# A change to a kernel

A Trainium2 kernel in raw Bass. Each change is traced through the code before it is run; then its result is given, and at the end why.

## The kernel

This version passes the check below. Parts that the changes do not touch are left out, as marked.

~~~python
from contextlib import ExitStack
import concourse.bass as bass
from concourse import mybir
F32 = mybir.dt.float32
F32R = mybir.dt.float32r
F16 = mybir.dt.float16
BF16 = mybir.dt.bfloat16
I32 = mybir.dt.int32
ALU = mybir.AluOpType
ACT = mybir.ActivationFunctionType
AX = mybir.AxisListType
HEADS = 16
DK = 8
EPS = 1e-5
GH = 4
TERMS = 3
ROWS = TERMS * GH * DK
VW = 27
def at(eng, sem, value):
    if not isinstance(value, int) or value > 0:
        eng.wait_ge(sem, value)
def flamingo(nc, x, ctx_in, g_xattn, g_ffn, Wq, bq, Wk, bk, Wv, bv, Wo, bo, Wg, bg, W1, b1, W2, b2, out, STAGE=9):
    B, T, D = x.shape
    KV, DC = ctx_in.shape[1:]
    NG = HEADS // GH
    CB = 4
    LOADS = 8
    XB = B // LOADS
    GW = GH * KV
    HALF = HEADS // 2
    SCALE = float(1.0 / (DK ** 0.5))
    E, _, F = W1.shape
    FC = F // 128
    TILE = 256
    SUB = TILE // 128
    TILES = 2 * B * T // TILE + E
    O_B1 = F
    O_W2 = F + FC
    O_B2 = O_W2 + FC * D
    BUNDLE = O_B2 + D
    es = ExitStack()
    with es:
        routed = nc.dram_tensor("routed", (TILES * TILE, D), F32, kind="Internal").ap()
        expert_out = nc.dram_tensor("expert_out", (TILES * TILE, D), F32, kind="Internal").ap()
        def sb(name, shape, dt=F32):
            return es.enter_context(nc.sbuf_tensor(name, shape, dt))
        def ps(name, shape, dt=F32):
            return es.enter_context(nc.psum_tensor(name, shape, dt))
        def sem(name):
            return es.enter_context(nc.semaphore(name))
        ident = sb("ident", [128, 128])
# ... lines 52 to 60 left out
        xs = sb("xs", [T, B, D])
        mean = sb("mean", [T, B, 2])
        rstd = sb("rstd", [T, B])
        shift = sb("shift", [T, B])
        half_power = sb("half_power", [T, B])
        early_ctx = sb("early_ctx", [128, B * KV])
# ... lines 67 to 75 left out
        xn = sb("xn", [T, 2, D])
# ... lines 77 to 82 left out
        early_p = sb("early_p", [128, 2 * HEADS * T])
# ... lines 84 to 94 left out
        before = sb("before", [T, T], BF16)
# ... lines 96 to 101 left out
        weight = sb("weight", [T, B, 2])
# ... lines 103 to 105 left out
        slots = sb("slots", [T, B, 2], I32)
        ntile = sb("ntile", [T, E])
        ntile_i = sb("ntile_i", [T, E], I32)
        cum = sb("cum", [T, 2, E])
        first_row = sb("first_row", [T, E])
        tile_no = sb("tile_no", [1, TILES])
        reached = sb("reached", [1, TILES, E - 1])
        tile_f = sb("tile_f", [1, TILES])
        tile_expert = sb("tile_expert", [1, TILES], I32)
        zeros = sb("zeros", [128, SUB * D])
        slot_now = sb("slot_now", [T, 2, 2], I32)
        def part(space, start, *dims):
            size = 1
            for d in dims:
                size *= d
            view = space[:, start:start + size]
            if len(dims) == 2:
                return view.rearrange("p (a b) -> p a b", b=dims[1])
            return view.rearrange("p (a b c) -> p a b c", b=dims[1], c=dims[2])
        wbuf = part(early_ctx, 0, 2, BUNDLE)
        hT = part(early_ctx, 2 * BUNDLE, 2, FC, TILE)
        xg = part(early_p, 0, 2, SUB, D)
        xgT = part(early_p, 2 * TILE, 2, TILE)
        yb = part(early_p, 4 * TILE, 2, SUB, D)
        picked = part(early_p, 6 * TILE, 2, 2, D)
        result = part(early_p, 8 * TILE, 2, D)
        s_ps = ps("s_ps", [T, 2, 512])
        st_ps = ps("st_ps", [128, 2, 2, 512])
        av_ps = ps("av_ps", [T, 512])
        misc_ps = ps("misc_ps", [128, 512])
        const_made = sem("const_made")
        weights_in = sem("weights_in")
# ... lines 138 to 173 left out
        x2_done = sem("x2_done")
        xbo_done = sem("xbo_done")
        stored = sem("stored")
        chain = sem("chain")
        pool_passed = sem("pool_passed")
        dve_passed = sem("dve_passed")
        zeros_made = sem("zeros_made")
        wg_in = sem("wg_in")
        experts_in = sem("experts_in")
        stat2 = sem("stat2")
        rstd2 = sem("rstd2")
        xn2_done = sem("xn2_done")
        xn2T_ps = sem("xn2T_ps")
# ... lines 187 to 193 left out
        row_done = sem("row_done")
        scattered = [sem(f"scattered{u}") for u in range(2)]
        cleared = sem("cleared")
# ... lines 197 to 200 left out
        xgT_sb = sem("xgT_sb")
        h_ps = sem("h_ps")
        h_sb = sem("h_sb")
        y_ps = sem("y_ps")
        y_done = sem("y_done")
        y_out = [sem(f"y_out{u}") for u in range(2)]
        slot_done = sem("slot_done")
        gathered = [sem(f"gathered{u}") for u in range(2)]
        res_chain = sem("res_chain")
        res_done = sem("res_done")
        res_out = [sem(f"res_out{u}") for u in range(2)]
        block = es.enter_context(nc.Block())
        STATS_DONE = B // 4 * 9
        KEYS_CLEAR = 6 + 2 * TERMS
        ALL_CONSTS = 13 + 2 * TERMS + 3
        LAST = 6
        def steps(eng, step):
            for k in range(LAST):
                step(k, k % 2)
            with eng.Fori(0, (B - LAST) // 2) as i:
                for u in range(2):
                    step(i * 2 + (LAST + u), u)
            for k in range(B, B + LAST):
                step(k, k % 2)
        def tile_steps(eng, step):
            for k in range(4):
                step(k, k % 2)
            with eng.Fori(0, (TILES - 4) // 2) as i:
                for u in range(2):
                    step(i * 2 + (4 + u), u)
            for k in range(TILES, TILES + 2):
                step(k, k % 2)
        def has_tile(k, lag):
            return not isinstance(k, int) or 0 <= k - lag < TILES
        def has(k, lag):
            return not isinstance(k, int) or 0 <= k - lag < B
        @block.sync
        def _(sp):
            def load_ctx(c, u):
                if isinstance(c, int):
                    at(sp, const_made, 3)
                else:
                    sp.wait_ge(ctxT_ps, c - 1)
                src = ctx_in[c * CB:(c + 1) * CB] if isinstance(c, int) else ctx_in[bass.ds(c * CB, CB)]
                sp.dma_start(ctx_rows[:, u, :, 0:DC], src.rearrange("b p d -> p b d")).then_inc(ctx_in_u[u], 16)
# ... lines 246 to 255 left out
            for u in range(2):
                load_ctx(u, u)
            sp.wait_ge(const_made, KEYS_CLEAR)
            for t in range(TERMS):
                sp.dma_start(wk3[DC:DC + 1, :, 32 * t:32 * t + 32],
                             bk.rearrange("(a g i) -> a g i", a=1, g=NG)).then_inc(weights_in, 16)
            for n in range(LOADS):
                sp.dma_start(xs[:, n * XB:(n + 1) * XB, :],
                             x[n * XB:(n + 1) * XB].rearrange("b p d -> p b d")).then_inc(x_in[n], 16)
            with sp.Fori(0, B // CB // 2 - 1) as i:
                for u in range(2):
                    load_ctx(i * 2 + (u + 2), u)
            sp.wait_ge(zeros_made, 1)
            sp.dma_start(routed.rearrange("(i p s) d -> p i (s d)", p=128, s=SUB),
                         zeros[:, :].unsqueeze(1).broadcast_to([128, TILES, SUB * D])).then_inc(cleared, 16)
            if STAGE == 1:
                sp.wait_ge(x2_done, B)
                sp.dma_start(out.rearrange("b p d -> p b d"), xs[:, :, :]).then_inc(stored, 16)
                sp.wait_ge(stored, 16)
            sp.wait_ge(av_done, 2 * B)
            view = experts
# ... lines 277 to 280 left out
            for c in range(FC):
                sp.dma_start(view[:, :, O_W2 + c * D:O_W2 + (c + 1) * D],
                             W2[:, c * 128:(c + 1) * 128, :].rearrange("e p d -> p e d")).then_inc(experts_in, 16)
            sp.dma_start(view[:, :, O_B2:BUNDLE], b2.partition_broadcast(128)).then_inc(experts_in, 16)
            for u in range(2):
                sp.wait_ge(scattered[u], 16 * B)
            def load_tile(i, u):
                if not isinstance(i, int):
                    sp.wait_ge(xgT_ps, i - 1)
                sp.dma_start(xg[:, u], routed[bass.ds(i * TILE, TILE), :].rearrange("(p s) d -> p s d", s=SUB)).then_inc(xg_in[u], 16)
            for u in range(2):
                load_tile(u, u)
            with sp.Fori(0, TILES // 2 - 1) as i:
                for u in range(2):
                    load_tile(i * 2 + (u + 2), u)
            with sp.Fori(0, B // 2) as i:
                for u in range(2):
                    b = i * 2 + u
                    sp.wait_ge(res_done, b + 1)
                    sp.dma_start(out[bass.ds(b, 1)].rearrange("a p d -> p (a d)"), result[:, u, :]).then_inc(res_out[u], 16)
            for u in range(2):
                sp.wait_ge(res_out[u], 16 * (B // 2))
        WEIGHT_LOADS = 16 * (4 * TERMS + 2)
        @block.gpsimd
        def _(pool):
            made = [0]
            def make(instruction):
                made[0] += 1
                instruction.then_inc(const_made, 1)
                pool.wait_ge(const_made, made[0])
            make(nc.gpsimd.memset(ident[:, :], 0.0))
            make(nc.gpsimd.affine_select(out=ident[:, :], in_=ident[:, :], compare_op=ALU.not_equal, fill=1.0,
# ... lines 313 to 327 left out
            make(nc.gpsimd.affine_select(out=before[:, :], in_=ones[:, :], compare_op=ALU.is_gt, fill=0.0,
                                         base=0, pattern=[[1, T]], channel_multiplier=-1))
            make(nc.gpsimd.iota(rank_e[:, :], pattern=[[-1, E]], base=E, channel_multiplier=0,
                                allow_small_or_imprecise_dtypes=True))
            make(nc.gpsimd.iota(tile_no[:, :], pattern=[[1, TILES]], base=0, channel_multiplier=0,
                                allow_small_or_imprecise_dtypes=True))
            nc.gpsimd.memset(zeros[:, :], 0.0).then_inc(zeros_made, 1)
            vv = vparts.rearrange("p b (h c) -> p (b h) c", c=VW)
            make(nc.gpsimd.memset(vv[:, :, DK:DK + 1], 1.0))
            make(nc.gpsimd.memset(vv[:, :, 2 * DK + 1:2 * DK + 2], 0.0))
            make(nc.gpsimd.memset(vv[:, :, 3 * DK + 2:3 * DK + 3], 0.0))
            pool.wait_ge(mean_done, B // 4 * 9 + 1)
            nc.gpsimd.tensor_tensor(rstd[:, :], rstd[:, :], half_power[:, :], ALU.pow).then_inc(rstd_done, 1)
            def step(k, u):
                if has(k, 1):
                    b = k - 1
                    pool.wait_ge(xn_done, k)
                    pool.wait_ge(km_done, k)
                    if isinstance(k, int) and k == 1:
                        pool.wait_ge(bo_scaled, 1)
                    nc.gpsimd.tensor_tensor(xs[:, b, :], xs[:, b, :], bo_rows[:, :], ALU.add).then_inc(xbo_done, 1)
                    v = 1 - u
                    pool.wait_ge(qh_done, k)
                    pool.wait_ge(xbo_done, k)
                    rows = qst[32:64, v]
                    nc.gpsimd.tensor_tensor(rows, qb[32:64, :, :], rows.bitcast(F32), ALU.subtract).then_inc(q_done, 1)
                if has(k, 0):
                    pool.wait_ge(k_done, k + 1)
                    at(pool, q_done, k)
                    at(pool, st_done, 2 * k - 2)
                    nc.gpsimd.tensor_tensor(
                        km[0:ROWS, u], kst[:, u].bitcast(F32).unsqueeze(2).broadcast_to([ROWS, NG, GH, KV]),
                        headmask[:, :].unsqueeze(1).unsqueeze(3).broadcast_to([ROWS, NG, GH, KV]),
                        ALU.mult).then_inc(km_done, 1)
            steps(pool, step)
            pool.wait_ge(stat2, B // 4 * 9 + 1)
            nc.gpsimd.tensor_tensor(rstd[:, :], rstd[:, :], half_power[:, :], ALU.pow).then_inc(rstd2, 1)
            pool.wait_ge(cleared, 16)
            with pool.Fori(0, B // 2) as i:
                for u in range(2):
                    b = i * 2 + u
                    pool.wait_ge(row_done, b * 2 + 2)
                    nc.gpsimd.sem_inc(pool_passed)
                    for c in range(2):
                        nc.gpsimd.indirect_dma_start(
                            out=routed, out_offset=bass.IndirectOffsetOnAxis(ap=slot_now[:, u, c:c + 1], axis=0),
                            in_=xn[:, u, :], in_offset=None).then_inc(scattered[u], 16)
            def store_y(i, u):
                pool.wait_ge(y_done, i + 1)
                pool.dma_start(expert_out[bass.ds(i * TILE, TILE), :].rearrange("(p s) d -> p s d", s=SUB),
                               yb[:, u]).then_inc(y_out[u], 16)
            with pool.Fori(0, TILES // 2) as i:
                for u in range(2):
                    store_y(i * 2 + u, u)
            for u in range(2):
                pool.wait_ge(y_out[u], 16 * (TILES // 2))
            with pool.Fori(0, B // 2) as i:
                for u in range(2):
                    b = i * 2 + u
                    pool.wait_ge(slot_done, b + 1)
                    nc.gpsimd.sem_inc(pool_passed)
                    for c in range(2):
                        nc.gpsimd.indirect_dma_start(
                            out=picked[:, u, c, :], out_offset=None, in_=expert_out,
                            in_offset=bass.IndirectOffsetOnAxis(ap=slot_now[:, u, c:c + 1], axis=0)).then_inc(gathered[u], 16)
        @block.scalar
        def _(act):
            act.dma_start(wg[:, :], Wg).then_inc(wg_in, 16)
            act.dma_start(bg_rows[:, :], bg.partition_broadcast(T)).then_inc(wg_in, 16)
            act.dma_start(wo[:, :], Wo).then_inc(gates_done, 16)
            act.dma_start(bo_rows[:, :], bo.partition_broadcast(T)).then_inc(gates_done, 16)
# ... lines 399 to 404 left out
            nc.scalar.activation(bo_rows[:, :], bo_rows[:, :], ACT.Copy, scale=gate[:, 0:1]).then_inc(bo_scaled, 1)
            act.wait_ge(const_made, 2)
            nc.scalar.activation(neg_ident[:, :], ident[:, :], ACT.Copy, scale=-1.0).then_inc(wo_scaled, 1)
            with act.Fori(0, B // CB // 2) as i:
                for u in range(2):
# ... lines 410 to 412 left out
                    nc.scalar.activation(ctxT_now[:, u, :], src, ACT.Copy).then_inc(ctxT_sb, 1)
                    nc.scalar.activation(ctxT[0:DC + 1, bass.ds(c * (CB * KV), CB * KV)], src, ACT.Copy).then_inc(ctxT_sb, 1)
                    act.wait_ge(v_ps, c + 1)
                    nc.scalar.activation(
# ... lines 417 to 419 left out
            def step(k, u):
                def exp(half, dst, done):
                    nc.scalar.activation(dst[:, u, half * HALF:(half + 1) * HALF, :],
                                         st_ps[0:KV, half, :, :].rearrange("p a (h q) -> p (a h) q", q=T),
                                         ACT.Exp, scale=SCALE).then_inc(done, 1)
                if has(k, 5):
                    v = 1 - u
                    act.wait_ge(ccT_ps, k - 4)
                    at(act, proj_done, k - 5)
                    nc.scalar.activation(ccT[:, v, :], misc_ps[:, 0:T], ACT.Copy).then_inc(ccT_sb, 1)
                if has(k, 0):
                    at(act, xnT_ps, k - 1)
                    one = (lambda t: t[:, k:k + 1] if isinstance(k, int) else t[:, bass.ds(k, 1)])
                    nc.scalar.activation(xn[:, u, :], xs[:, k, :], ACT.Identity, bias=one(shift),
                                         scale=one(rstd)).then_inc(xn_done, 1)
                if has(k, 2):
                    act.wait_ge(st_done, 2 * k - 3)
# ... lines 437 to 446 left out
                if has(k, 0):
                    act.wait_ge(xnT_ps, k + 1)
                    at(act, q_ps, k - 1)
                    nc.scalar.activation(xnT[:, u, :], misc_ps[:, 0:T], ACT.Copy).then_inc(xnT_sb, 1)
                if has(k, 2):
                    act.wait_ge(st_done, 2 * k - 2)
# ... lines 453 to 460 left out
            with act.Fori(0, B // 2) as i:
                for u in range(2):
                    b = i * 2 + u
                    act.wait_ge(xn2T_ps, b + 1)
                    nc.scalar.activation(xnT[:, u, :], misc_ps[:, 0:T], ACT.Copy).then_inc(xn2T_sb, 1)
            act.wait_ge(logits_done, 1)
            nc.scalar.activation(probs[:, :, :], logits[:, :, :], ACT.Exp).then_inc(gate_exp, 1)
            def hidden(i, u):
                act.wait_ge(h_ps, i + 1)
                act.wait_ge(w1_done, i + 1)
                if not isinstance(i, int):
                    act.wait_ge(y_ps, i - 1)
                for c in range(FC):
                    nc.scalar.activation(hT[:, u, c, :], st_ps[:, u, c // 2, (c % 2) * TILE:(c % 2 + 1) * TILE],
                                         ACT.Gelu_apprx_tanh, bias=wbuf[:, u, O_B1 + c:O_B1 + c + 1]).then_inc(h_sb, 1)
            for u in range(2):
                hidden(u, u)
            with act.Fori(0, TILES // 2 - 1) as i:
                for u in range(2):
                    hidden(i * 2 + (u + 2), u)
        @block.vector
        def _(dve):
            def statistics(first, count, done):
                with dve.Fori(0, count // 4) as i:
                    for j in range(4):
                        nc.vector.bn_stats(stats[:, j, :], xs[:, i * 4 + (first + j), :]).then_inc(done, 1)
                    for j in range(4):
                        dve.wait_ge(done, i * 9 + (first // 4 * 9 + j + 1))
                        nc.vector.sem_inc(dve_passed)
                        nc.vector.bn_aggr(moments[:, j, :], stats[:, j, :]).then_inc(done, 1)
                    dve.wait_ge(done, i * 9 + (first // 4 * 9 + 8))
                    nc.vector.tensor_copy(mean[:, bass.ds(i * 4 + first, 4), :], moments[:, :, :]).then_inc(done, 1)
                    dve.wait_ge(done, i * 9 + (first // 4 * 9 + 9))
            for n in range(LOADS):
                dve.wait_ge(x_in[n], 16)
                statistics(n * XB, XB, mean_done)
            nc.vector.tensor_scalar(rstd[:, :], mean[:, :, 1], EPS, None, ALU.add).then_inc(mean_done, 1)
            with dve.Fori(0, B // CB // 2) as i:
                for u in range(2):
# ... lines 500 to 503 left out
                    dve.wait_ge(v1_done, c + 1)
                    nc.vector.tensor_tensor(rest, v, parts[:, :, 0:DK], ALU.subtract).then_inc(v_chain, 1)
                    dve.wait_ge(v_chain, c * 3 + 1)
                    nc.vector.tensor_copy(parts[:, :, DK + 1:2 * DK + 1], rest).then_inc(v_chain, 1)
                    dve.wait_ge(v_chain, c * 3 + 2)
                    nc.vector.tensor_tensor(parts[:, :, 2 * DK + 2:3 * DK + 2], rest, parts[:, :, DK + 1:2 * DK + 1],
                                            ALU.subtract).then_inc(v_chain, 1)
            dve.wait_ge(rstd_done, 1)
            nc.vector.scalar_tensor_tensor(out=shift[:, :], in0=mean[:, :, 0], scalar=-1.0, in1=rstd[:, :],
                                           op0=ALU.mult, op1=ALU.mult).then_inc(mean_done, 1)
            dve.wait_ge(weights_in, WEIGHT_LOADS)
            def step(k, u):
                def maxima(g):
                    dve.wait_ge(s_done, 4 * k - 3 + g)
                    if g == 0:
                        at(dve, st_done, 2 * k - 4)
                    nc.vector.tensor_reduce(
                        mx[:, 1 - u, g * GH:(g + 1) * GH],
                        s_ps[:, g % 2, 0:GW].rearrange("p (h k) -> p h k", h=GH), AX.X, ALU.max).then_inc(max_done, 1)
                def low_part(g):
                    v = 1 - u
                    if g % 2 == 0:
                        dve.wait_ge(exp_done, 2 * k - 5 + g // 2)
                        dve.wait_ge(p1_done, 2 * k - 5 + g // 2)
                        at(dve, av_done, 2 * k - 9 + g // 2)
                    hs = slice(g * GH, (g + 1) * GH)
                    nc.vector.tensor_tensor(p2[:, v, hs, :], p32[:, v, hs, :], p1[:, v, hs, :],
                                            ALU.subtract).then_inc(p2_done, 1)
                if has(k, 3):
                    low_part(0)
                if has(k, 5):
                    b = k - 5
                    dve.wait_ge(proj_done, k - 4)
                    dve.wait_ge(xbo_done, k - 4)
                    nc.vector.tensor_tensor(xs[:, b, :], misc_ps[:, 0:D], xs[:, b, :], ALU.add).then_inc(x2_done, 1)
                if has(k, 3):
                    low_part(1)
# ... lines 541 to 578 left out
            def link(instruction):
                made[0] += 1
                instruction.then_inc(chain, 1)
                dve.wait_ge(chain, made[0])
# ... lines 583 to 586 left out
            def norm2(b, u, done):
                nc.vector.tensor_scalar(xn[:, u, :], xs[:, b, :], mean[:, b, 0:1], rstd[:, bass.ds(b, 1)],
                                        ALU.subtract, ALU.mult).then_inc(done, 1)
# ... lines 590 to 621 left out
            nc.vector.tensor_tensor(chosen[:, :, :], onehot[:, :, 0, :], onehot[:, :, 1, :],
                                    ALU.add).then_inc(chosen_done, 1)
            link(nc.vector.tensor_tensor(row_stat[:, :], top[:, :, 0], top[:, :, 1], ALU.add))
            link(nc.vector.tensor_scalar(row_stat[:, :], row_stat[:, :], 1e-8, None, ALU.add))
# ... lines 626 to 670 left out
                                         cum[0:1, c, 0:E - 1].unsqueeze(1).broadcast_to([1, TILES, E - 1]), ALU.is_ge))
            link(nc.vector.tensor_reduce(tile_f[:, :], reached[:, :, :], AX.X, ALU.add))
            nc.vector.tensor_copy(tile_expert[:, :], tile_f[:, :]).then_inc(table_done, 1)
            def dispatch(b, u):
                if not isinstance(b, int):
                    dve.wait_ge(scattered[u], (b - u) * 16)
                norm2(b, u, row_done)
                nc.vector.tensor_copy(slot_now[:, u, :], slots[:, b, :]).then_inc(row_done, 1)
            for u in range(2):
                dispatch(u, u)
            with dve.Fori(0, B // 2 - 1) as i:
                for u in range(2):
                    dispatch(i * 2 + (u + 2), u)
            dve.wait_ge(table_done, 1)
            dve.wait_ge(experts_in, 16 * (2 + 2 * FC))
            def tile_step(k, u):
                if has_tile(k, 0):
                    dve.wait_ge(xgT_ps, k + 1)
                    if has_tile(k, 2):
                        dve.wait_ge(h_ps, k - 1)
                    nc.vector.tensor_copy(xgT[:, u, :], misc_ps[:, 0:TILE]).then_inc(xgT_sb, 1)
                    idx = tile_expert[0:1, k:k + 1] if isinstance(k, int) else tile_expert[0:1, bass.ds(k, 1)]
                    e = dve.value_load(idx, min_val=0, max_val=E - 1)
                    if has_tile(k, 2):
                        dve.wait_ge(h_sb, (k - 1) * FC)
                    nc.vector.tensor_copy(wbuf[:, u, 0:O_W2], arena[:, bass.ds(e * BUNDLE, O_W2)]).then_inc(w1_done, 1)
                if has_tile(k, 2):
                    dve.wait_ge(y_ps, k - 1)
                    if has_tile(k, 4):
                        dve.wait_ge(y_out[u], (k - u) * 8 - 16)
                    nc.vector.tensor_tensor(yb[:, u], s_ps[:, u, 0:TILE].rearrange("p (s d) -> p s d", s=SUB),
                                            wbuf[:, u, O_B2:BUNDLE].unsqueeze(1).broadcast_to([128, SUB, D]), ALU.add).then_inc(y_done, 1)
                if has_tile(k, 0):
                    if has_tile(k, 2):
                        dve.wait_ge(y_done, k - 1)
                    nc.vector.tensor_copy(wbuf[:, u, O_W2:BUNDLE],
                                          arena[:, bass.ds(e * BUNDLE + O_W2, BUNDLE - O_W2)]).then_inc(w2_done, 1)
            tile_steps(dve, tile_step)
            def place_of(b, u):
                nc.vector.tensor_copy(slot_now[:, u, :], slots[:, b, :]).then_inc(slot_done, 1)
            def finish(b, u, later):
                dve.wait_ge(gathered[u], (b - u) * 16 + 32)
                if later:
                    dve.wait_ge(res_out[u], (b - u) * 8)
                nc.vector.scalar_tensor_tensor(out=result[:, u, :], in0=picked[:, u, 0, :],
                                               scalar=weight[:, b, 0:1], in1=xs[:, b, :],
                                               op0=ALU.mult, op1=ALU.add).then_inc(res_chain, 1)
                dve.wait_ge(res_chain, b + 1)
                nc.vector.scalar_tensor_tensor(out=result[:, u, :], in0=picked[:, u, 1, :],
                                               scalar=weight[:, b, 1:2], in1=result[:, u, :],
                                               op0=ALU.mult, op1=ALU.add).then_inc(res_done, 1)
            for u in range(2):
                dve.wait_ge(scattered[u], 16 * B)
            for u in range(2):
                place_of(u, u)
            for u in range(2):
                finish(u, u, False)
                place_of(u + 2, u)
            with dve.Fori(0, B // 2 - 2) as i:
                for u in range(2):
                    b = i * 2 + (u + 2)
                    finish(b, u, True)
                    place_of(b + 2, u)
            for u in range(2):
                finish(B - 2 + u, u, True)
        @block.tensor
        def _(pe):
            pe.wait_ge(const_made, ALL_CONSTS)
            pe.wait_ge(weights_in, WEIGHT_LOADS)
            pe.wait_ge(wo_scaled, 2)
            def values(c, u):
                first = isinstance(c, int)
                pe.wait_ge(ctx_in_u[u], 16 if first else (c - u) * 8 + 16)
                dst = misc_ps if u == 0 else av_ps
                for j in range(CB):
                    last = nc.tensor.transpose(dst[0:DC + 1, j * KV:(j + 1) * KV], ctx_rows[:, u, j, :],
                                               ident[0:KV, 0:KV])
                last.then_inc(ctxT_ps, 1)
                pe.wait_ge(ctxT_sb, c * 2 + 2)
                if not first:
                    pe.wait_ge(v_chain, c * 3 - 5)
                for j in range(CB):
                    last = nc.tensor.matmul(st_ps[0:KV, u, 0, j * D:(j + 1) * D],
                                            ctxT_now[:, u, j * KV:(j + 1) * KV], wv[:, :], start=True, stop=True)
                last.then_inc(v_ps, 1)
            for u in range(2):
                values(u, u)
# ... lines 758 to 760 left out
            def step(k, u):
                def scores_t(half):
                    if half == 0:
                        pe.wait_ge(max_done, 4 * k - 4)
                    at(pe, p1_done, 2 * k - 5 + half)
                    for n in range(HALF):
                        h = half * HALF + n
                        dst = st_ps[0:KV, half, n // GH, (n % GH) * T:(n % GH + 1) * T]
                        nc.tensor.matmul(dst, km[:, u, h // GH, h % GH, :], qst[:, u, h // GH, :],
                                         start=True, stop=False)
                        last = nc.tensor.matmul(dst, mx[:, u, h:h + 1].broadcast_to([T, KV]), neg_ident[:, :],
                                                start=False, stop=True)
                    last.then_inc(st_done, 1)
                def scores(g):
                    v = 1 - u
                    if g == 0:
                        pe.wait_ge(q_done, k)
                        pe.wait_ge(km_done, k)
                    at(pe, max_done, 4 * k - 5 + g)
                    nc.tensor.matmul(s_ps[:, g % 2, 0:GW], qst[:, v, g, :],
                                     km[:, v, g].rearrange("p h k -> p (h k)"),
                                     start=True, stop=True).then_inc(s_done, 1)
                def weighted(half):
                    b = k - 4
                    if half == 0:
                        pe.wait_ge(p2_done, 4 * k - 12)
                        at(pe, osum_done, k - 4)
                    for h in range(half * HALF, (half + 1) * HALF):
                        nc.tensor.matmul(av_ps[:, h * VW:(h + 1) * VW], p1[:, u, h, :],
                                         vparts[:, b, h * VW:(h + 1) * VW], start=True, stop=False)
                        last = nc.tensor.matmul(av_ps[:, h * VW + DK + 1:(h + 1) * VW], p2[:, u, h, :],
                                                vparts[:, b, h * VW:h * VW + 2 * DK + 2], start=False, stop=True)
                    last.then_inc(av_done, 1)
# ... lines 794 to 803 left out
                if has(k, 5):
                    pe.wait_ge(ccT_sb, k - 4)
                    nc.tensor.matmul(misc_ps[:, 0:D], ccT[:, 1 - u, :], wo[:, :], start=True, stop=True).then_inc(proj_done, 1)
                if has(k, 2):
                    scores_t(0)
                if has(k, 0):
# ... lines 810 to 813 left out
                    for g in range(NG):
                        last = nc.tensor.matmul(misc_ps[0:ROWS, g * KV:(g + 1) * KV], wk3[:, g, :],
                                                ctxT[:, bass.ds(k * KV, KV)], start=True, stop=True)
                    last.then_inc(k_ps, 1)
                if has(k, 4):
                    weighted(1)
                if has(k, 2):
                    scores_t(1)
                if has(k, 0):
                    pe.wait_ge(xn_done, k + 1)
                    pe.wait_ge(k_done, k + 1)
                    nc.tensor.transpose(misc_ps[:, 0:T], xn[:, u, :], ident[:, :]).then_inc(xnT_ps, 1)
                if has(k, 1):
                    scores(0)
                    scores(1)
                if has(k, 0):
                    pe.wait_ge(xnT_sb, k + 1)
                    for g in range(NG):
                        last = nc.tensor.matmul(misc_ps[0:ROWS, g * T:(g + 1) * T], wq3[:, g, :], xnT[:, u, :],
                                                start=True, stop=True)
                    last.then_inc(q_ps, 1)
                if has(k, 1):
                    scores(2)
# ... lines 837 to 843 left out
            with pe.Fori(0, B // 2) as i:
                for u in range(2):
                    b = i * 2 + u
                    pe.wait_ge(xn2_done, b + 1)
                    pe.wait_ge(xn2T_sb, b)
                    nc.tensor.transpose(misc_ps[:, 0:T], xn[:, u, :], ident[:, :]).then_inc(xn2T_ps, 1)
                    pe.wait_ge(xn2T_sb, b + 1)
                    nc.tensor.matmul(av_ps[:, bass.ds(b * E, E)], xnT[:, u, :], wg[:, :],
                                     start=True, stop=True).then_inc(gate_done, 1)
            pe.wait_ge(chosen_done, 1)
            pe.wait_ge(max_done, 4 * B)
            rows = chosen[:, :, :].rearrange("p b e -> p (b e)")
            nc.tensor.matmul(s_ps[:, 0, :], ones[:, :], rows, start=True, stop=True).then_inc(count_done, 1)
            nc.tensor.matmul(s_ps[:, 1, :], before[:, :], rows, start=True, stop=True).then_inc(count_done, 1)
            def tile_step(k, u):
                if has_tile(k, 0):
                    pe.wait_ge(xg_in[u], (k // 2) * 16 + 16 if isinstance(k, int) else (k - u) * 8 + 16)
                    at(pe, xgT_sb, k)
                    for s_ in range(SUB):
                        last = nc.tensor.transpose(misc_ps[:, s_ * 128:(s_ + 1) * 128], xg[:, u, s_, :], ident[:, :])
                    last.then_inc(xgT_ps, 1)
                if has_tile(k, 1):
                    v = 1 - u
                    pe.wait_ge(xgT_sb, k)
                    pe.wait_ge(w1_done, k)
                    if has_tile(k, 3):
                        pe.wait_ge(h_sb, (k - 2) * FC)
                    for c in range(FC):
                        last = nc.tensor.matmul(st_ps[:, v, c // 2, (c % 2) * TILE:(c % 2 + 1) * TILE],
                                                wbuf[:, v, c * 128:(c + 1) * 128], xgT[:, v, :], start=True, stop=True)
                    last.then_inc(h_ps, 1)
                if has_tile(k, 2):
                    pe.wait_ge(h_sb, (k - 1) * FC)
                    pe.wait_ge(w2_done, k - 1)
                    if has_tile(k, 4):
                        pe.wait_ge(y_done, k - 3)
                    for s_ in range(SUB):
                        for c in range(FC):
                            last = nc.tensor.matmul(s_ps[:, u, s_ * D:(s_ + 1) * D],
                                                    hT[:, u, c, s_ * 128:(s_ + 1) * 128],
                                                    wbuf[:, u, O_W2 + c * D:O_W2 + (c + 1) * D],
                                                    start=(c == 0), stop=(c == FC - 1))
                    last.then_inc(y_ps, 1)
            pe.wait_ge(table_done, 1)
            tile_steps(pe, tile_step)
_INS = ['x', 'ctx_512', 'g_xattn', 'g_ffn', 'L0_xattn_Wq', 'L0_xattn_bq', 'L0_xattn_Wk', 'L0_xattn_bk', 'L0_xattn_Wv',
        'L0_xattn_bv', 'L0_xattn_Wo', 'L0_xattn_bo', 'L0_ffn_Wg', 'L0_ffn_bg', 'L0_ffn_W1', 'L0_ffn_b1', 'L0_ffn_W2',
        'L0_ffn_b2']
def kernel(**inputs):
# ... lines 893 to 898 left out
    for name in _INS:
        a = _np.ascontiguousarray(inputs[name])
        arrays[f"in_{name}"] = a
        args.append(nc.dram_tensor(f"in_{name}", a.shape, _mybir.dt.from_np(a.dtype), kind="ExternalInput").ap())
    shape = inputs["x"].shape
    args.append(nc.dram_tensor("out_x", shape, _mybir.dt.float32, kind="ExternalOutput").ap())
# ... lines 905 to 907 left out
~~~

## The check

Each version is built for the chip and then run in the instruction-level simulator with its race detector on. The run must end, and the outputs must be finite and agree with the reference within bounds. A version can fail by a data race, a semaphore race, a deadlock, NaN or inf, wrong values, a read of memory that it has not written, or a refusal by the build. The simulator fills memory that was never written with NaN and refuses most reads of bytes that still belong to an earlier tile.

## Change 1, to the kernel above

~~~diff
--- before.py
+++ after.py
@@ -34,14 +34,15 @@
     TILE = 256
     SUB = TILE // 128
     TILES = 2 * B * T // TILE + E
+    RB = 4
     O_B1 = F
     O_W2 = F + FC
     O_B2 = O_W2 + FC * D
     BUNDLE = O_B2 + D
     es = ExitStack()
     with es:
-        routed = nc.dram_tensor("routed", (TILES * TILE, D), F32, kind="Internal").ap()
-        expert_out = nc.dram_tensor("expert_out", (TILES * TILE, D), F32, kind="Internal").ap()
+        routed = nc.dram_tensor("routed", (TILES * TILE, D + 1), F32, kind="Internal").ap()
+        expert_out = nc.dram_tensor("expert_out", (2 * B * T + TILES * TILE, D), F32, kind="Internal").ap()
         def sb(name, shape, dt=F32):
             return es.enter_context(nc.sbuf_tensor(name, shape, dt))
         def ps(name, shape, dt=F32):
@@ -112,7 +113,11 @@
         reached = sb("reached", [1, TILES, E - 1])
         tile_f = sb("tile_f", [1, TILES])
         tile_expert = sb("tile_expert", [1, TILES], I32)
-        zeros = sb("zeros", [128, SUB * D])
+        zeros = sb("zeros", [128, SUB * (D + 1)])
+        spare_row = sb("spare_row", [128, TILES, SUB], I32)
+        result_row = sb("result_row", [T, B, 2], I32)
+        row_first = sb("row_first", [128, 2, SUB], I32)
+        row_now = sb("row_now", [128, 2, SUB], I32)
         slot_now = sb("slot_now", [T, 2, 2], I32)
         def part(space, start, *dims):
             size = 1
@@ -124,11 +129,11 @@
             return view.rearrange("p (a b c) -> p a b c", b=dims[1], c=dims[2])
         wbuf = part(early_ctx, 0, 2, BUNDLE)
         hT = part(early_ctx, 2 * BUNDLE, 2, FC, TILE)
-        xg = part(early_p, 0, 2, SUB, D)
-        xgT = part(early_p, 2 * TILE, 2, TILE)
-        yb = part(early_p, 4 * TILE, 2, SUB, D)
-        picked = part(early_p, 6 * TILE, 2, 2, D)
-        result = part(early_p, 8 * TILE, 2, D)
+        nrow = part(early_ctx, 2 * BUNDLE + 2 * FC * TILE, 2, 2, D + 1)
+        xgT = part(early_p, 0, 2, TILE)
+        yb = part(early_p, 2 * TILE, 2, SUB, D)
+        picked = part(early_p, 4 * TILE, 2, RB, 2 * D)
+        xg = part(early_p, 4 * TILE + 4 * RB * D, 2, SUB, D + 1)
         s_ps = ps("s_ps", [T, 2, 512])
         st_ps = ps("st_ps", [128, 2, 2, 512])
         av_ps = ps("av_ps", [T, 512])
@@ -177,7 +182,6 @@
         chain = sem("chain")
         pool_passed = sem("pool_passed")
         dve_passed = sem("dve_passed")
-        zeros_made = sem("zeros_made")
         wg_in = sem("wg_in")
         experts_in = sem("experts_in")
         stat2 = sem("stat2")
@@ -204,15 +208,16 @@
         y_ps = sem("y_ps")
         y_done = sem("y_done")
         y_out = [sem(f"y_out{u}") for u in range(2)]
-        slot_done = sem("slot_done")
-        gathered = [sem(f"gathered{u}") for u in range(2)]
+        row_first_done = sem("row_first_done")
+        row_now_done = sem("row_now_done")
+        picked_in = [sem(f"picked_in{u}") for u in range(2)]
         res_chain = sem("res_chain")
         res_done = sem("res_done")
-        res_out = [sem(f"res_out{u}") for u in range(2)]
+        res_out = sem("res_out")
         block = es.enter_context(nc.Block())
         STATS_DONE = B // 4 * 9
         KEYS_CLEAR = 6 + 2 * TERMS
-        ALL_CONSTS = 13 + 2 * TERMS + 3
+        ALL_CONSTS = 16 + 2 * TERMS + 3
         LAST = 6
         def steps(eng, step):
             for k in range(LAST):
@@ -265,9 +270,14 @@
             with sp.Fori(0, B // CB // 2 - 1) as i:
                 for u in range(2):
                     load_ctx(i * 2 + (u + 2), u)
-            sp.wait_ge(zeros_made, 1)
+            sp.wait_ge(const_made, ALL_CONSTS)
             sp.dma_start(routed.rearrange("(i p s) d -> p i (s d)", p=128, s=SUB),
-                         zeros[:, :].unsqueeze(1).broadcast_to([128, TILES, SUB * D])).then_inc(cleared, 16)
+                         zeros[:, :].unsqueeze(1).broadcast_to([128, TILES, SUB * (D + 1)])).then_inc(cleared, 16)
+            sp.wait_ge(cleared, 16)
+            with nc.allow_non_contiguous_dma("one number per row"):
+                for s_ in range(SUB):
+                    sp.dma_start(routed.rearrange("(i p s) d -> p i s d", p=128, s=SUB)[:, :, s_, D],
+                                 spare_row[:, :, s_].bitcast(F32)).then_inc(cleared, 16)
             if STAGE == 1:
                 sp.wait_ge(x2_done, B)
                 sp.dma_start(out.rearrange("b p d -> p b d"), xs[:, :, :]).then_inc(stored, 16)
@@ -287,19 +297,25 @@
             def load_tile(i, u):
                 if not isinstance(i, int):
                     sp.wait_ge(xgT_ps, i - 1)
+                    sp.wait_ge(row_first_done, i - 1)
                 sp.dma_start(xg[:, u], routed[bass.ds(i * TILE, TILE), :].rearrange("(p s) d -> p s d", s=SUB)).then_inc(xg_in[u], 16)
             for u in range(2):
                 load_tile(u, u)
             with sp.Fori(0, TILES // 2 - 1) as i:
                 for u in range(2):
                     load_tile(i * 2 + (u + 2), u)
-            with sp.Fori(0, B // 2) as i:
-                for u in range(2):
-                    b = i * 2 + u
-                    sp.wait_ge(res_done, b + 1)
-                    sp.dma_start(out[bass.ds(b, 1)].rearrange("a p d -> p (a d)"), result[:, u, :]).then_inc(res_out[u], 16)
             for u in range(2):
-                sp.wait_ge(res_out[u], 16 * (B // 2))
+                sp.wait_ge(y_out[u], 16 * SUB * (TILES // 2))
+            def load_picked(c, u):
+                if not isinstance(c, int):
+                    sp.wait_ge(res_done, (c - 1) * RB)
+                sp.dma_start(picked[:, u], expert_out[bass.ds(c * (RB * T * 2), RB * T * 2), :].rearrange(
+                    "(b t c) d -> t b (c d)", b=RB, c=2)).then_inc(picked_in[u], 16)
+            for u in range(2):
+                load_picked(u, u)
+            with sp.Fori(0, B // RB // 2 - 1) as i:
+                for u in range(2):
+                    load_picked(i * 2 + (u + 2), u)
         WEIGHT_LOADS = 16 * (4 * TERMS + 2)
         @block.gpsimd
         def _(pool):
@@ -331,7 +347,10 @@
                                 allow_small_or_imprecise_dtypes=True))
             make(nc.gpsimd.iota(tile_no[:, :], pattern=[[1, TILES]], base=0, channel_multiplier=0,
                                 allow_small_or_imprecise_dtypes=True))
-            nc.gpsimd.memset(zeros[:, :], 0.0).then_inc(zeros_made, 1)
+            make(nc.gpsimd.iota(result_row[:, :, :], pattern=[[2 * T, B], [1, 2]], base=0, channel_multiplier=2))
+            make(nc.gpsimd.memset(zeros[:, :], 0.0))
+            make(nc.gpsimd.iota(spare_row[:, :, :], pattern=[[TILE, TILES], [1, SUB]], base=2 * B * T,
+                                channel_multiplier=SUB))
             vv = vparts.rearrange("p b (h c) -> p (b h) c", c=VW)
             make(nc.gpsimd.memset(vv[:, :, DK:DK + 1], 1.0))
             make(nc.gpsimd.memset(vv[:, :, 2 * DK + 1:2 * DK + 2], 0.0))
@@ -362,34 +381,26 @@
             steps(pool, step)
             pool.wait_ge(stat2, B // 4 * 9 + 1)
             nc.gpsimd.tensor_tensor(rstd[:, :], rstd[:, :], half_power[:, :], ALU.pow).then_inc(rstd2, 1)
-            pool.wait_ge(cleared, 16)
+            pool.wait_ge(cleared, 16 + 16 * SUB)
             with pool.Fori(0, B // 2) as i:
                 for u in range(2):
                     b = i * 2 + u
-                    pool.wait_ge(row_done, b * 2 + 2)
+                    pool.wait_ge(row_done, b * 3 + 3)
                     nc.gpsimd.sem_inc(pool_passed)
                     for c in range(2):
                         nc.gpsimd.indirect_dma_start(
                             out=routed, out_offset=bass.IndirectOffsetOnAxis(ap=slot_now[:, u, c:c + 1], axis=0),
-                            in_=xn[:, u, :], in_offset=None).then_inc(scattered[u], 16)
-            def store_y(i, u):
-                pool.wait_ge(y_done, i + 1)
-                pool.dma_start(expert_out[bass.ds(i * TILE, TILE), :].rearrange("(p s) d -> p s d", s=SUB),
-                               yb[:, u]).then_inc(y_out[u], 16)
+                            in_=nrow[:, u, c, :], in_offset=None).then_inc(scattered[u], 16)
             with pool.Fori(0, TILES // 2) as i:
                 for u in range(2):
-                    store_y(i * 2 + u, u)
-            for u in range(2):
-                pool.wait_ge(y_out[u], 16 * (TILES // 2))
-            with pool.Fori(0, B // 2) as i:
-                for u in range(2):
-                    b = i * 2 + u
-                    pool.wait_ge(slot_done, b + 1)
+                    k = i * 2 + u
+                    pool.wait_ge(row_now_done, k + 1)
+                    pool.wait_ge(y_done, k + 1)
                     nc.gpsimd.sem_inc(pool_passed)
-                    for c in range(2):
+                    for s_ in range(SUB):
                         nc.gpsimd.indirect_dma_start(
-                            out=picked[:, u, c, :], out_offset=None, in_=expert_out,
-                            in_offset=bass.IndirectOffsetOnAxis(ap=slot_now[:, u, c:c + 1], axis=0)).then_inc(gathered[u], 16)
+                            out=expert_out, out_offset=bass.IndirectOffsetOnAxis(ap=row_now[:, u, s_:s_ + 1], axis=0),
+                            in_=yb[:, u, s_, :], in_offset=None).then_inc(y_out[u], 16)
         @block.scalar
         def _(act):
             act.dma_start(wg[:, :], Wg).then_inc(wg_in, 16)
@@ -478,6 +489,11 @@
             with act.Fori(0, TILES // 2 - 1) as i:
                 for u in range(2):
                     hidden(i * 2 + (u + 2), u)
+            with act.Fori(0, B // RB) as i:
+                act.wait_ge(res_done, i * RB + RB)
+                act.dma_start(out[bass.ds(i * RB, RB)].rearrange("b p d -> p b d"),
+                              xs[:, bass.ds(i * RB, RB), :]).then_inc(res_out, 16)
+            act.wait_ge(res_out, 16 * (B // RB))
         @block.vector
         def _(dve):
             def statistics(first, count, done):
@@ -674,7 +690,10 @@
             def dispatch(b, u):
                 if not isinstance(b, int):
                     dve.wait_ge(scattered[u], (b - u) * 16)
-                norm2(b, u, row_done)
+                nc.vector.tensor_scalar(nrow[:, u, :, 0:D], xs[:, b, :].unsqueeze(1).broadcast_to([T, 2, D]),
+                                        mean[:, b, 0:1], rstd[:, bass.ds(b, 1)],
+                                        ALU.subtract, ALU.mult).then_inc(row_done, 1)
+                nc.vector.tensor_copy(nrow[:, u, :, D].bitcast(I32), result_row[:, b, :]).then_inc(row_done, 1)
                 nc.vector.tensor_copy(slot_now[:, u, :], slots[:, b, :]).then_inc(row_done, 1)
             for u in range(2):
                 dispatch(u, u)
@@ -684,8 +703,16 @@
             dve.wait_ge(table_done, 1)
             dve.wait_ge(experts_in, 16 * (2 + 2 * FC))
             def tile_step(k, u):
+                if has_tile(k, 2):
+                    if has_tile(k, 4):
+                        dve.wait_ge(y_out[u], (k - u) * 8 * SUB - 16 * SUB)
+                    dve.wait_ge(row_first_done, k - 1)
+                    nc.vector.tensor_copy(row_now[:, u, :], row_first[:, u, :]).then_inc(row_now_done, 1)
                 if has_tile(k, 0):
                     dve.wait_ge(xgT_ps, k + 1)
+                    if has_tile(k, 2):
+                        dve.wait_ge(row_now_done, k - 1)
+                    nc.vector.tensor_copy(row_first[:, u, :], xg[:, u, :, D].bitcast(I32)).then_inc(row_first_done, 1)
                     if has_tile(k, 2):
                         dve.wait_ge(h_ps, k - 1)
                     nc.vector.tensor_copy(xgT[:, u, :], misc_ps[:, 0:TILE]).then_inc(xgT_sb, 1)
@@ -696,8 +723,6 @@
                     nc.vector.tensor_copy(wbuf[:, u, 0:O_W2], arena[:, bass.ds(e * BUNDLE, O_W2)]).then_inc(w1_done, 1)
                 if has_tile(k, 2):
                     dve.wait_ge(y_ps, k - 1)
-                    if has_tile(k, 4):
-                        dve.wait_ge(y_out[u], (k - u) * 8 - 16)
                     nc.vector.tensor_tensor(yb[:, u], s_ps[:, u, 0:TILE].rearrange("p (s d) -> p s d", s=SUB),
                                             wbuf[:, u, O_B2:BUNDLE].unsqueeze(1).broadcast_to([128, SUB, D]), ALU.add).then_inc(y_done, 1)
                 if has_tile(k, 0):
@@ -706,33 +731,19 @@
                     nc.vector.tensor_copy(wbuf[:, u, O_W2:BUNDLE],
                                           arena[:, bass.ds(e * BUNDLE + O_W2, BUNDLE - O_W2)]).then_inc(w2_done, 1)
             tile_steps(dve, tile_step)
-            def place_of(b, u):
-                nc.vector.tensor_copy(slot_now[:, u, :], slots[:, b, :]).then_inc(slot_done, 1)
-            def finish(b, u, later):
-                dve.wait_ge(gathered[u], (b - u) * 16 + 32)
-                if later:
-                    dve.wait_ge(res_out[u], (b - u) * 8)
-                nc.vector.scalar_tensor_tensor(out=result[:, u, :], in0=picked[:, u, 0, :],
-                                               scalar=weight[:, b, 0:1], in1=xs[:, b, :],
-                                               op0=ALU.mult, op1=ALU.add).then_inc(res_chain, 1)
-                dve.wait_ge(res_chain, b + 1)
-                nc.vector.scalar_tensor_tensor(out=result[:, u, :], in0=picked[:, u, 1, :],
-                                               scalar=weight[:, b, 1:2], in1=result[:, u, :],
-                                               op0=ALU.mult, op1=ALU.add).then_inc(res_done, 1)
-            for u in range(2):
-                dve.wait_ge(scattered[u], 16 * B)
-            for u in range(2):
-                place_of(u, u)
-            for u in range(2):
-                finish(u, u, False)
-                place_of(u + 2, u)
-            with dve.Fori(0, B // 2 - 2) as i:
-                for u in range(2):
-                    b = i * 2 + (u + 2)
-                    finish(b, u, True)
-                    place_of(b + 2, u)
-            for u in range(2):
-                finish(B - 2 + u, u, True)
+            with dve.Fori(0, B // RB // 2) as i:
+                for u in range(2):
+                    c = i * 2 + u
+                    dve.wait_ge(picked_in[u], i * 16 + 16)
+                    for w in range(2):
+                        done = res_chain if w == 0 else res_done
+                        for j in range(RB):
+                            b = c * RB + j
+                            if w == 1:
+                                dve.wait_ge(res_chain, b + 1)
+                            nc.vector.scalar_tensor_tensor(
+                                out=xs[:, b, :], in0=picked[:, u, j, w * D:(w + 1) * D], scalar=weight[:, b, w:w + 1],
+                                in1=xs[:, b, :], op0=ALU.mult, op1=ALU.add).then_inc(done, 1)
         @block.tensor
         def _(pe):
             pe.wait_ge(const_made, ALL_CONSTS)
@@ -860,7 +871,7 @@
                     pe.wait_ge(xg_in[u], (k // 2) * 16 + 16 if isinstance(k, int) else (k - u) * 8 + 16)
                     at(pe, xgT_sb, k)
                     for s_ in range(SUB):
-                        last = nc.tensor.transpose(misc_ps[:, s_ * 128:(s_ + 1) * 128], xg[:, u, s_, :], ident[:, :])
+                        last = nc.tensor.transpose(misc_ps[:, s_ * 128:(s_ + 1) * 128], xg[:, u, s_, 0:D], ident[:, :])
                     last.then_inc(xgT_ps, 1)
                 if has_tile(k, 1):
                     v = 1 - u
~~~

### Trace

1. Hunks in order.
 - Sizes: `RB = 4`; `routed` rows become D+1 wide; `expert_out` grows by 2*B*T rows.
 - SBUF: `zeros` is widened; `spare_row`, `result_row`, `row_first` and `row_now` are new.
 - Views: `nrow` is carved from `early_ctx`; `xgT`, `yb`, `picked` and `xg` are re-placed in `early_p`; `result` goes.
 - Semaphores: `zeros_made`, `slot_done`, `gathered` go; `row_first_done`, `row_now_done`, `picked_in` arrive; `res_out` becomes single; `ALL_CONSTS` rises by 3.
 - sync: clears `routed`, writes row numbers in column D, loads tiles under one more wait, then loads `picked` in chunks.
 - gpsimd: three more `make` calls; scatters `nrow`; scatters `yb` by `row_now`; the gather goes.
 - scalar: stores `xs` chunks to `out`.
 - vector: `dispatch` fills `nrow`; `tile_step` carries row numbers; the finish loop works in `xs`.
 - tensor: the transpose reads `xg[:, u, s_, 0:D]`.

2. Shapes. D = HEADS*DK = 128 and T = 128. The count matmul fills a 512-wide bank with B*E columns. B=64, E=8 serves as an example, giving TILES = 72.

3. `early_p` has 2*16*128 = 4096 columns. `xgT` takes 0..511, `yb` 512..1023, `picked` 2*4*256 = 2048 from 1024 to 3071, and `xg` 2*2*129 = 516 from 3072 to 3587. These are disjoint and inside. The old attention data there is finished, since sync passed `av_done, 2 * B` before any tile load, and the other views are written only downstream of tile loads.

4. `nrow` starts behind wbuf and hT and takes 516 columns. Is `early_ctx` (B*KV) wide enough? With F=256, FC=2, BUNDLE = 642 and the end is 1284+1024+516 = 2824, under 4096 for KV=64. F and KV are not printed, so the exact sum cannot be formed; nothing printed shows an overflow. PE's reads of ctxT end in the attention steps, long before DVE reaches `dispatch` through the gating chain. The area does not touch wbuf or hT, so dropping DVE's final wait on `scattered` exposes nothing there.

5. Constants. The three added `make` calls (result_row, zeros, spare_row) match 13→16. They sit after the keys constants, so `KEYS_CLEAR` = 12 keeps its meaning. Sync now waits ALL_CONSTS. Could that be circular? The gpsimd `make` calls wait only on their own count, so no. The new SBUF costs 576+512+32+8 bytes, about 1.1 KiB per partition.

6. Clearing. The source is [128, TILES, 258] and the destination `(s d)` is 2*129 = 258, so they agree. The Trainium skill's DMA page says DMAs are not ordered by queue; `sp.wait_ge(cleared, 16)` separates the zero fill from the column-D writes. Those two go to different s and share no element. gpsimd waits 16+32 = 48, all three transfers, before scattering. Each column write has 128*72 = 9216 elements, 576 per engine over 16 engines, far under 65,535. Non-contiguity is allowed explicitly.

7. Row numbers. `spare_row` is 2BT + 256*i + 2*p + s, matching routed row i*256+p*2+s; the largest is 16384+18431, the last row of `expert_out`. `result_row` is 256*b + 2*p + c, the layout `(b t c)` read later. Each (b,t,c) goes to its own slot and carries its own number, so rows 0..16383 are each written exactly once and padding goes above. Values stay below 2^24, so int32 `tensor_copy` is exact. The bits cross as 4-byte words and no arithmetic reads column D as a float.

8. Dispatch. Per b there are three `row_done` increments: b=0 gives 3, b=1 gives 6, and b=63 gives 192. gpsimd waits `b * 3 + 3`: 3, 6, 192. Reuse at b=2 waits `scattered[0]` 32, both DMAs of b=0; b=63 waits `scattered[1]` 992 = 31*32. `nrow` [T,2,D] matches the broadcast input, and column D is [T,2] against `result_row[:, b, :]`. All 129 columns are written before the DMA.

9. `row_first` and `row_now`. Step 0 waits xgT_ps 1 and copies xg's column, count 1. Step 2 waits row_first_done 1, copies row_now (count 1), then waits row_now_done 1 and overwrites row_first[0]. Step 4 waits y_out[0] ≥ 64-32 = 32, both scatters of tile 0; step 5 gives 32 on slot 1; step 40 gives 640-32 = 608 = 19*32, tiles 0..36. Step 72 waits 1120 = 35*32, and row_first_done 71. Step 73 waits row_first_done 72, and the final row_now_done is 72. Every count is exact.

10. The `y_out` wait moved ahead of the yb write. Does yb still have cover? The wait is earlier in the same DVE step and for the same tile, so both row_now and yb are free. gpsimd waits row_now_done k+1 and y_done k+1 before both scatters. Could it hang? Step k needs tile k-4's scatters, whose row_now and yb came in step k-2. No cycle forms.

11. xg reuse. Loading tile i waits xgT_ps i-1 and `row_first_done, i - 1`: tile 2 waits 1 and 1, tile 71 waits 70 and 70. Both readers of the slot are covered. DVE's read of xg follows PE's xg_in wait through xgT_ps.

12. Final loads. Sync waits y_out[u] ≥ 16*2*36 = 1152, all scatters on each slot. `load_picked` c=2 waits res_done 4, c=3 waits 8, c=15 waits 56: chunk c-2 is finished. DVE waits picked_in[u] 16, 32, …, 128 for i=0..7, each one 16-increment load per chunk. The Trainium skill warns about two DMAs sharing a semaphore; here each slot has its own, and a reload waits for consumption.

13. Finish arithmetic. w=0 adds weight0*picked into xs[b], counting res_chain b+1; w=1 waits `res_chain, b + 1` before reading xs[b]. That wait also covers same-engine read-after-write. In-place input and output have the same pattern. Earlier xs reads by DVE in dispatch lie behind the routed, expert and picked chain. `weight` is written earlier; those lines are left out (partly left out: kernel, step).

14. Output. ACT waits res_done 4i+4, stores four xs rows, and DVE never writes those rows again. It ends on res_out 256 = 16*16, only the total. The removed waits on `result`, `gathered` and the old `res_out` go with the buffer and the gather they protected.

15. Operands. The transpose reads 128 contiguous columns of a 129-column row, with fp32 element alignment kept. Scatter sources have 129 and 128 elements, equal to their target rows. No gpsimd instruction touches PSUM. The same-size bitcasts of strided views change no element size.

16. Weighing. No fault was met. The riskiest new access is the reuse of `row_now` and `yb` under scatters in flight, closed by `dve.wait_ge(y_out[u], (k - u) * 8 * SUB - 16 * SUB)`. The remaining doubt is the unprinted width of `early_ctx` and the SBUF total. The forecast is a pass.

Verdict before the run: it passes the check (chance of passing: 87 in 100).

### Result

The version passed the check.

## Why change 1 passed

A near version failed with a data race:

~~~text
RaceCondition: Single-core race (core 0)
WRITE(expert_out) without proper synchronization with prior op WRITE(expert_out) that updates y_out1 to 1072, but this WRITE only waited on y_out1 >= 1056. Both are SDMA packets (numbered per (queue, engine) ring, over the whole run, in the order their producers registered them): prior is packet #262 on SWDGE queue 0 (qPoolDynamic) engine 8; current is packet #264 on SWDGE queue 0 (qPoolDynamic) engine 8: same ring (engine 8), but no packet from #262 up to (not including) #264 carries DMB or WB, and a bit on the later packet itself orders nothing before it. Remedy: DMB or WB on the earlier pac [cut]
[cut]
~~~

From that version to this one:

~~~diff
--- before.py
+++ after.py
@@ -43,5 +43,5 @@
     with es:
         routed = nc.dram_tensor("routed", (TILES * TILE, D + 1), F32, kind="Internal").ap()
-        expert_out = nc.dram_tensor("expert_out", (2 * B * T + TILE, D), F32, kind="Internal").ap()
+        expert_out = nc.dram_tensor("expert_out", (2 * B * T + TILES * TILE, D), F32, kind="Internal").ap()
         def sb(name, shape, dt=F32):
             return es.enter_context(nc.sbuf_tensor(name, shape, dt))
@@ -114,5 +114,6 @@
         tile_f = sb("tile_f", [1, TILES])
         tile_expert = sb("tile_expert", [1, TILES], I32)
-        padding = sb("padding", [128, SUB, D + 1])
+        zeros = sb("zeros", [128, SUB * (D + 1)])
+        spare_row = sb("spare_row", [128, TILES, SUB], I32)
         result_row = sb("result_row", [T, B, 2], I32)
         row_first = sb("row_first", [128, 2, SUB], I32)
@@ -272,6 +273,10 @@
             sp.wait_ge(const_made, ALL_CONSTS)
             sp.dma_start(routed.rearrange("(i p s) d -> p i (s d)", p=128, s=SUB),
-                         padding[:, :, :].rearrange("p s d -> p (s d)").unsqueeze(1).broadcast_to(
-                             [128, TILES, SUB * (D + 1)])).then_inc(cleared, 16)
+                         zeros[:, :].unsqueeze(1).broadcast_to([128, TILES, SUB * (D + 1)])).then_inc(cleared, 16)
+            sp.wait_ge(cleared, 16)
+            with nc.allow_non_contiguous_dma("one number per row"):
+                for s_ in range(SUB):
+                    sp.dma_start(routed.rearrange("(i p s) d -> p i s d", p=128, s=SUB)[:, :, s_, D],
+                                 spare_row[:, :, s_].bitcast(F32)).then_inc(cleared, 16)
             if STAGE == 1:
                 sp.wait_ge(x2_done, B)
@@ -344,6 +349,6 @@
                                 allow_small_or_imprecise_dtypes=True))
             make(nc.gpsimd.iota(result_row[:, :, :], pattern=[[2 * T, B], [1, 2]], base=0, channel_multiplier=2))
-            make(nc.gpsimd.memset(padding[:, :, 0:D], 0.0))
-            make(nc.gpsimd.iota(padding[:, :, D].bitcast(I32), pattern=[[1, SUB]], base=2 * B * T,
+            make(nc.gpsimd.memset(zeros[:, :], 0.0))
+            make(nc.gpsimd.iota(spare_row[:, :, :], pattern=[[TILE, TILES], [1, SUB]], base=2 * B * T,
                                 channel_multiplier=SUB))
             vv = vparts.rearrange("p b (h c) -> p (b h) c", c=VW)
@@ -377,5 +382,5 @@
             pool.wait_ge(stat2, B // 4 * 9 + 1)
             nc.gpsimd.tensor_tensor(rstd[:, :], rstd[:, :], half_power[:, :], ALU.pow).then_inc(rstd2, 1)
-            pool.wait_ge(cleared, 16)
+            pool.wait_ge(cleared, 16 + 16 * SUB)
             with pool.Fori(0, B // 2) as i:
                 for u in range(2):
~~~

The easiest place to break is the indirect scatter into `expert_out`. Scatters of neighbouring tiles use different slots, and nothing orders their writes, so no row may be named by two of them. Here `spare_row` has `pattern=[[TILE, TILES], [1, SUB]], base=2 * B * T`. A padding row left in `routed` therefore carries 2BT + 256i + 2p + s, a number unique to its tile, and `expert_out` has `TILES * TILE` extra rows to hold them. Real rows carry the unique `result_row`.

The near version had one `padding` tile broadcast to all tiles and only `TILE` extra rows, so the same p and s in two tiles aimed at one row. The message fits with B=64. After 128 packets for the `routed` scatters, #262 is likely tile 67, s_=0. Its increment brings y_out1 to 33*32+16 = 1072. #264 is then likely tile 68, s_=0, covered on y_out1 only to 1056.

The rule comes from the message: two DMA writes of the same bytes need ordering between them, such as a wait, and a shared ring gives none. The Trainium skill's DMA page agrees that DMAs through one engine are not ordered. The added column-D writes are kept safe by `sp.wait_ge(cleared, 16)` before them and by `pool.wait_ge(cleared, 16 + 16 * SUB)` before the scatter.

On a chip. No chip run of this version is shown, and a pass in the simulator leaves that open.

The trace in hindsight. The forecast was right. Step 7 decided it: it computed `spare_row` per tile, found the largest number to be the last row of `expert_out`, and so gave distinct targets. It did not say that unordered scatters depend on this, and step 16 named "the reuse of `row_now` and `yb`" as the riskiest access, so the write-write hazard was closed only by implication. Steps 2 and 4 used example sizes, and the `early_ctx` width and SBUF total rested on unprinted shapes; the pass settles that both fit the build. Step 13 rested on left-out lines for `weight`.

To carry over. When a gather becomes a scatter by row numbers carried with the data, check that padding rows also get distinct targets across all scatters that no wait separates, even if their values are discarded.
